# A change to a kernel

A Trainium2 kernel in raw Bass. Each change is traced through the code before it is run; then its result is given, and at the end why.

## The inputs

The reference program's inputs, by name, type and shape:

~~~text
x: float32 [4, 1024, 256]
ctx_768: float32 [4, 64, 192]
L0_xattn_Wq1: float32 [256, 1024]
L0_xattn_Wk1: float32 [256, 1024]
L0_xattn_Wv1: float32 [256, 1024]
L0_xattn_Wo1: float32 [1024, 256]
L0_xattn_bo1: float32 [256]
L0_xattn_Wq2: float32 [256, 1024]
L0_xattn_Wk2: float32 [192, 1024]
L0_xattn_Wv2: float32 [192, 1024]
L0_xattn_Wo2: float32 [1024, 256]
L0_xattn_bo2: float32 [256]
L0_xattn_Wp: float32 [256, 2048]
L0_xattn_bp: float32 [2048]
L0_xattn_W2: float32 [1024, 256]
L0_xattn_b2: float32 [256]
L0_xattn_g1: float32 [256]
L0_xattn_be1: float32 [256]
L0_xattn_g2: float32 [256]
L0_xattn_be2: float32 [256]
L0_xattn_g3: float32 [256]
L0_xattn_be3: float32 [256]
~~~

## The kernel

This version passes the check below. Parts that the changes do not touch are left out, as marked.

~~~python
from collections import namedtuple
from contextlib import ExitStack
import concourse.bass as bass
from concourse import mybir
from concourse.alu_op_type import AluOpType as ALU
F32 = mybir.dt.float32
F32R = mybir.dt.float32r
ACT = mybir.ActivationFunctionType
AX = mybir.AxisListType
PART = 128
BANK = 512
EPS = 1e-5
SEMAPHORES = """
    x_loaded0 x_loaded1 cols_loaded ctx_loaded wkv2_loaded0 wkv2_loaded1 wqk_loaded wv_loaded wq2_loaded wo2_loaded
    wo1_loaded rows_loaded bp_loaded keys2_stored values2_stored keys2_loaded values2_loaded wp_loaded w2_loaded
    xf_loaded0 xf_loaded1 xf_loaded2 xf_loaded3 x1_stored x2_stored y_stored
    const padded wqk_split wv_split ffn_split probs_added bias_added bias3_added scaled2 keys2_lo
    ctx_turned ctx_product wq2_turned keys2_product values2_product ln_turned qk_projected v_projected first_scored
    max_turned scored attended summed out1_product scored2 turned2 out2_product up_product down_product
    ctx_copied kv2_v keys2_v values2_v ln_stats ln_agg ln_rstd ln_rows ln_negated hT_full_v hT_lo split_lo row_max max_in
    sum_inverse oT_scaled x1_added x2_added soft_max soft_sub soft_sum soft_inverse p2T_v gated u_lo y_added
    ln_root ln_centred ln_rows_a hT_hi hT_full kv2_a wq2T_in keys2_a values2_a split_hi v_copied shift_in exponential oT_written sum_copied
    keys2_hi keys2_lo_v exp2_first exp2 p2T_a gelu u_hi values2_hi values2_lo
"""
Semaphores = namedtuple("Semaphores", SEMAPHORES.split())
class Waits:
    def __init__(self, engine):
        self.engine, self.seen = engine, {}
    def wait_ge(self, semaphore, value):
        if self.seen.get(semaphore.name, 0) < value:
            self.engine.wait_ge(semaphore, value)
            self.seen[semaphore.name] = value
def numbered(keys):
    return {key: i + 1 for i, key in enumerate(keys)}
def block_kernel(nc, x, ctx, Wq1, Wk1, Wv1, Wo1, bo1, Wq2, Wk2, Wv2, Wo2, bo2, Wp, bp, W2, b2,
                 g1, be1, g2, be2, g3, be3, out):
    B, N, DIM = x.shape
    M, CD = ctx.shape[1:]
    INNER = Wq1.shape[1]
    DH = 64
    HEADS = INNER // DH
    HB = HEADS // 2
    SCALE = DH ** -0.5
    FF = W2.shape[0]
    KT = DIM // PART
    PAIRS = HEADS // 2
    TILES = N // PART
    CHUNKS = N // BANK
    TPC = BANK // PART
    FT = FF // PART
    CREST = CD - PART
    NCH = B * CHUNKS
    GROUPS_B = PAIRS // 4
    GROUPS = B * GROUPS_B
    BC = PAIRS * CHUNKS
    NC = B * BC
    QB = BC * TILES // 4
    SPELLS = B * QB
    VRING = TILES + 4
    PROBS = 6
    PRING = PAIRS + 1
    NT = B * TILES
    ROUNDS = NC * TILES
    TERMS = ((0, 0), (0, 1), (1, 0))
    FIRST = ((0, 0),)
    stack = ExitStack()
    with stack:
        def sb(name, shape, dt=F32):
            return stack.enter_context(nc.sbuf_tensor(name, shape, dt))
        def ps(name, shape):
            return stack.enter_context(nc.psum_tensor(name, shape, F32))
        def overlay(*specs):
            with ExitStack() as scope:
                return [scope.enter_context(nc.sbuf_tensor(n, [PART, *shape], dt)) for n, shape, dt in specs]
        ident = sb("ident", [PART, PART])
        eps = sb("eps", [PART, 1])
        cols = sb("cols", [PART, 6, KT])
        bp_col = sb("bp_col", [PART, 2 * FT])
        rows = sb("rows", [PART, 3, DIM])
        xres = sb("xres", [PART, 2, TILES, DIM])
# ... lines 81 to 125 left out
        QF = 2 * FF // 4
        (wp0, wp1, wp2, wp3, _, crossB, w2, turned_lo0, turned_lo1, turned_lo2, _, valuesA_lo, valuesB_lo, probs2, crossA, probs0, probs1, turned0, turned1, nmax2, lsum2, rsum2,
         _, turned2, valuesA, valuesB, _) = overlay(
            *((f"wp{q}", [2, KT, 2, QF // 2], F32R) for q in range(4)),
# ... lines 130 to 141 left out
            ("turned_1", [PAIRS, PART], F32R),
            *((name, [2, HEADS], F32) for name in ("nmax2", "lsum2", "rsum2")),
            ("wqk_rest", [BANK - 6 * HEADS], F32),
            ("turned_2", [PAIRS, PART], F32R),
            ("valuesA", [PAIRS, DIM], F32R),
# ... lines 147 to 152 left out
        wp_in = (wp0_in, wp1_in, wp2_in, wp3_in)
        keys_hl, probs = (crossA, crossB), (probs0, probs1, probs2)
        values = ((valuesA, valuesA_lo), (valuesB, valuesB_lo))
        turned = ((turned0, turned_lo0), (turned1, turned_lo1), (turned2, turned_lo2))
# ... lines 157 to 167 left out
        SC = [ps(f"score{i}", [PART, 2 * BANK]) for i in range(2)]
        FS = ps("first_score", [PART, 2 * BANK])
        PV = ps("attn_out", [PART, BANK])
        PJ = ps("project", [PART, BANK])
        banks = {"S0a": SC[0][:, 0:BANK], "S0b": SC[0][:, BANK:], "S1a": SC[1][:, 0:BANK],
                 "S1b": SC[1][:, BANK:], "T0": FS[:, 0:BANK], "T1": FS[:, BANK:], "PV": PV[:, :], "PJ": PJ[:, :]}
        keys2_dram = nc.dram_tensor("keys2_all", (PART, B, KT * INNER), F32, kind="Internal").ap()
        values2_dram = nc.dram_tensor("values2_all", (PART, B // 2, PAIRS, 2, DIM), F32, kind="Internal").ap()
        x1_dram = nc.dram_tensor("x_middle1", (B - 1, PART, TILES, DIM), F32, kind="Internal").ap()
        x2_dram = nc.dram_tensor("x_middle2", (NCH // 2, PART, TPC, DIM), F32, kind="Internal").ap()
        s = Semaphores(*(stack.enter_context(nc.semaphore(name)) for name in Semaphores._fields))
# ... lines 179 to 182 left out
        ORDER = [0, B - 1, *range(1, B - 1)]
        FORDER = [(i + NCH // 2) % NCH for i in range(NCH)]
        TURNS = [(norm, i) for norm in (1, 2, 3) for i in range(NCH)]
        turn_of = {key: i for i, key in enumerate(TURNS)}
        ROWS_A = [(norm, i) for norm, i in TURNS if norm == 1 and i >= CHUNKS or norm == 2 and i < CHUNKS]
# ... lines 188 to 202 left out
        def rows_there(key):
            return ((s.ln_rows_a, TPC * rows_of_a[key]) if key in rows_of_a
                    else (s.ln_rows, TPC * rows_of_v[key]))
        def turned_by(key, k=KT - 1):
            return KT * turn_of[key] + k + 1
        def xf_loads(n):
            return n // 4 + (1 if n % 4 < CHUNKS else 0) - (1 if n >= NCH else 0)
        def weights_of(P):
            c = (P % PAIRS) * PART
            return slice(c, c + PART)
        CTX_BANKS = ("S0a", "S0b", "S1a", "S1b", "PV", "PJ")
        def ctx_there(n):
            return (s.kv2_a if n % 2 else s.kv2_v), n // 2 + 1
        def fold_banks(n):
            return CTX_BANKS[2 * n % 6], CTX_BANKS[2 * n % 6 + 1]
        PASSES = ((0, 6, 11, 17), (0, 9, 14, 19))
        def p_tile(R):
            n = R % PROBS
            return pT_first[:, n] if n < 4 else pT_more[:, n - 4]
        def next_norm(b, c):
            return (1, CHUNKS * (b + 1) + c) if b + 1 < B else (2, c)
        def first_pass(q):
            C = q // 2 + 1
            return [(C, 8 * (q % 2) + n) for n in range(8)] if C < NC else []
# ... lines 227 to 257 left out
        def quarters(q):
            C = q // 2 - 1
            if q == SPELLS - 2:
                return C, (0, 1, 2, 3)
            return (C, (2 * (q % 2), 2 * (q % 2) + 1)) if C >= 0 and q < SPELLS - 2 else (C, ())
        def v_slot(D, jt):
            return (TILES * D + jt) % VRING
        @block.tensor
        def _(e):
            need = Waits(e)
            free = dict.fromkeys(banks, ((s.const, 0),))
            first_used = [0]
            def bank_free(*names):
                for name in names:
                    for semaphore, value in free[name]:
                        need.wait_ge(semaphore, value)
            def turn_half(key, k, bank):
                need.wait_ge(*rows_there(key))
                need.wait_ge(s.const, 2)
                bank_free(bank)
                for j in range(TPC):
                    last = e.transpose(banks[bank][:, j * PART:(j + 1) * PART],
                                       xn[:, j, k * PART:(k + 1) * PART], ident[:, :])
                last.then_inc(s.ln_turned, 1)
                free[bank] = ((s.hT_lo, turned_by(key, k)),)
            def turn_norm(key, through=("T0", "T1")):
                for k, bank in enumerate(through):
                    turn_half(key, k, bank)
            def normed(key):
                need.wait_ge(s.hT_hi, turned_by(key))
                need.wait_ge(s.hT_lo, turned_by(key))
            def context_turn():
                for a in range(2):
                    for k, rows_k in ((0, PART), (1, CREST)):
                        bank = f"T{k}"
                        need.wait_ge(s.ctx_loaded, 16)
                        need.wait_ge(s.const, 2)
                        bank_free(bank)
                        e.transpose(banks[bank][0:rows_k, 0:PART], ctx_sb[:, a, k * PART:k * PART + rows_k],
                                    ident[:, :]).then_inc(s.ctx_turned, 1)
                        free[bank] = ((s.ctx_copied, 2 * a + k + 1),)
            def context_product(n):
                i, p = divmod(n, PAIRS)
                bank = CTX_BANKS[n % 6]
                need.wait_ge(s.ctx_copied, 4)
                need.wait_ge(s.padded, 2)
                need.wait_ge(wkv2_loaded[i], 32)
                bank_free(bank)
                for k in range(2):
                    last = e.matmul(banks[bank][:, 0:B * M], wkv2[:, i, k, p * PART:(p + 1) * PART], ctxT[:, k, :, :],
                                    start=(k == 0), stop=(k == 1))
                last.then_inc(s.ctx_product, 1)
                free[bank] = (ctx_there(n),)
            def turn_wq2():
                for k in range(KT):
                    for h in range(PAIRS // 4):
                        bank = f"T{(2 * k + h) % 2}"
                        need.wait_ge(s.wq2_loaded, 16)
                        bank_free(bank)
                        for j in range(4):
                            p = 4 * h + j
                            last = e.transpose(banks[bank][:, j * PART:(j + 1) * PART],
                                               wq2[:, k, p * PART:(p + 1) * PART], ident[:, :])
                        last.then_inc(s.wq2_turned, 1)
                        free[bank] = ((s.wq2T_in, 2 * k + h + 1),)
            def fold_keys(p):
                need.wait_ge(s.wq2T_in, 4)
                need.wait_ge(*ctx_there(p))
                bank_free(*fold_banks(p))
                for k in range(KT):
                    for head, bank in enumerate(fold_banks(p)):
                        r = slice(head * DH, (head + 1) * DH)
                        last = e.matmul(banks[bank][:, k * B * M:(k + 1) * B * M], wq2T[r, p, k * PART:(k + 1) * PART],
                                        kv2[r, 0, p, :], start=True, stop=True)
                last.then_inc(s.keys2_product, 1)
                for semaphore, bank in zip((s.keys2_v, s.keys2_a), fold_banks(p)):
                    free[bank] = ((semaphore, p + 1),)
            def fold_values(n):
                half, b2 = divmod(n, B // 2)
# ... lines 337 to 346 left out
                for semaphore, bank in zip((s.values2_v, s.values2_a), fold_banks(n + PAIRS)):
                    free[bank] = ((semaphore, n + 1),)
            def project_qk(P, u, bank="PJ"):
                kind, c = (1 if u < 2 else 0), u % 2
                need.wait_ge(s.wqk_split, 2 * (P + 1))
                normed((1, P // PAIRS * CHUNKS + c))
                bank_free(bank)
                for i, (w, h) in enumerate(TERMS):
                    for k in range(KT):
                        last = e.matmul(banks[bank], wqk[:, P % 2, w, kind, k, :],
                                        hT[:, h, k, c * BANK:(c + 1) * BANK],
                                        start=(i == k == 0), stop=(i == 2 and k == KT - 1))
                last.then_inc(s.qk_projected, 1)
                free[bank] = ((s.split_lo, qk_of[P, u]),)
            def project_v(D, jt, bank="PJ"):
                need.wait_ge(s.wv_split, 2 * (D + 1))
                normed((1, D // GROUPS_B * CHUNKS + jt // TPC))
                bank_free(bank)
                for i, (h, w) in enumerate(TERMS):
                    for k in range(KT):
                        last = e.matmul(banks[bank], hT[:, h, k, jt * PART:(jt + 1) * PART], wv[:, w, k, :],
                                        start=(i == k == 0), stop=(i == 2 and k == KT - 1))
                last.then_inc(s.v_projected, 1)
                free[bank] = ((s.v_copied, TILES * D + jt + 1),)
            def first_score(C, i):
                P, c, t, half, head = C // CHUNKS, C % CHUNKS, i // 4, i // 2 % 2, i % 2
# ... lines 373 to 384 left out
            def pass_free():
                need.wait_ge(s.row_max, first_used[0])
            def turn_max(C, bank="PJ"):
                need.wait_ge(s.max_in, TPC * (C + 1))
                need.wait_ge(s.const, 2)
                bank_free(bank)
                for t in range(TPC):
                    last = e.transpose(banks[bank][:, t * PART:(t + 1) * PART], maxima[:, C % 2, t, :], ident[:, :])
                last.then_inc(s.max_turned, 1)
                free[bank] = ((s.shift_in, C + 1),)
            def score(R, part, head):
                C, jt = R // TILES, R % TILES
# ... lines 397 to 407 left out
                else:
                    need.wait_ge(s.shift_in, C + 1)
                    need.wait_ge(s.const, 8)
                    e.matmul(bank, pick[r, :], shift[r, C % 2, :], start=False, stop=True).then_inc(s.scored, 1)
                    free[f"S{R % 2}" + "ab"[head]] = ((s.exponential, R + 1),)
            def attend(R):
                C, jt = R // TILES, R % TILES
# ... lines 415 to 424 left out
                if jt == TILES - 1:
                    free["PV"] = ((s.oT_written, C + 1),)
            def sum_keys(C, bank="PJ"):
                need.wait_ge(s.probs_added, (TILES - 1) * (C + 1))
                need.wait_ge(s.const, 5)
                bank_free(bank)
                for head in range(2):
                    last = e.matmul(banks[bank][head * DH:(head + 1) * DH, :], ones[:, :], acc[:, C % 2, head, :],
                                    start=True, stop=True)
                last.then_inc(s.summed, 1)
                free[bank] = ((s.sum_copied, C + 1),)
            def out1(b, t, bank="PJ"):
                need.wait_ge(s.oT_scaled, BC * (b + 1) - (1 if t < TPC else 0))
                need.wait_ge(s.wo1_loaded, 16)
                bank_free(bank)
                for p in range(PAIRS):
                    last = e.matmul(banks[bank][:, 0:DIM], oT[:, (PAIRS * b + p) % PRING, t * PART:(t + 1) * PART],
                                    wo1[:, p, :], start=(p == 0), stop=(p == PAIRS - 1))
                last.then_inc(s.out1_product, 1)
                free[bank] = ((s.x1_added, TILES * b + t + 1),)
            def whole_array(jobs):
                if jobs:
                    pass_free()
                for job in jobs:
                    if job[0] == "qk":
                        project_qk(*job[1:])
                    elif job[0] == "v":
                        project_v(*job[1:])
                    elif job[0] == "max":
                        turn_max(*job[1:])
                    elif job[0] == "out1":
                        out1(*job[1:])
                    else:
                        turn_half(*job[1:])
            def score2(i):
                j, half_n = i // TILES, i // TPC % 2
                for half in range(2):
                    bank = f"S{i % 2}" + "ab"[half]
                    normed((2, i // TPC))
                    need.wait_ge(s.keys2_hi, KT * (j + 1))
                    if j:
                        need.wait_ge(s.keys2_lo, KT * j)
                    else:
                        need.wait_ge(s.keys2_lo_v, KT)
                    bank_free(bank)
                    for n, (h, w) in enumerate(TERMS):
                        for k in range(KT):
                            last = e.matmul(banks[bank], hT[:, h, k, i % TILES * PART:(i % TILES + 1) * PART],
                                            keys_hl[j % 2][:, w, k, half * BANK:(half + 1) * BANK],
                                            start=(n == k == 0), stop=(n == 2 and k == KT - 1))
                    last.then_inc(s.scored2, 1)
                free[f"S{i % 2}a"] = ((s.exp2_first, i + 1),)
                free[f"S{i % 2}b"] = ((s.soft_sub, i + 1),)
            def turn2(i):
                for half in range(2):
                    bank = f"T{half}"
                    need.wait_ge(s.scaled2, i + 1)
                    bank_free(bank)
                    for j in range(4):
                        p = half * 4 + j
                        last = e.transpose(banks[bank][:, j * PART:(j + 1) * PART],
                                           probs[i % 3][:, p * PART:(p + 1) * PART], ident[:, :])
                    last.then_inc(s.turned2, 1)
                    free[bank] = ((s.p2T_v, 2 * i + half + 1),)
            def out2(i):
                bank, j = ("PJ", "PV")[i % 2], i // TILES
                need.wait_ge(s.p2T_a, 2 * i + 2)
                need.wait_ge(s.values2_hi, 2 * (j + 1))
                bank_free(bank)
                for n, (w, v) in enumerate(TERMS):
                    if w:
                        need.wait_ge(s.p2T_v, 2 * i + 2)
                    if v:
                        need.wait_ge(s.values2_lo, 2 * (j + 1))
                    for p in range(PAIRS):
                        last = e.matmul(banks[bank][:, 0:DIM], turned[i % 3][w][:, p, :], values[j % 2][v][:, p, :],
                                        start=(n == p == 0), stop=(n == 2 and p == PAIRS - 1))
                last.then_inc(s.out2_product, 1)
                free[bank] = ((s.x2_added, i + 1),)
            def ffn_up(c, f):
                i = c * FT + f
                q, o = f * 4 // FT, f % (FT // 4) * PART
                for which, bank in ((1, ("S0a", "S1a")[f % 2]), (0, ("S0b", "S1b")[f % 2])):
                    normed((3, c))
                    need.wait_ge(s.ffn_split, 4 * (q + 1))
                    bank_free(bank)
                    for term, (w, h) in enumerate(TERMS):
                        for k in range(KT):
                            last = e.matmul(banks[bank], wp[q][:, w, k, which, o:o + PART],
                                            hT[:, h, k, (c % 2) * BANK:(c % 2 + 1) * BANK],
                                            start=(term == k == 0), stop=(term == 2 and k == KT - 1))
                    last.then_inc(s.up_product, 1)
                    free[bank] = ((s.gelu if which else s.gated, i + 1),)
            def ffn_down(c, j):
                bank = ("PV", "PJ")[j % 2]
                need.wait_ge(s.u_hi, FT * (c + 1))
                need.wait_ge(s.u_lo, FT * (c + 1))
                need.wait_ge(s.ffn_split, 16)
                bank_free(bank)
                for i, (o, h) in enumerate(TERMS):
                    for f in range(FT):
                        last = e.matmul(banks[bank][:, 0:DIM], uT[c % 2][:, o, f, j * PART:(j + 1) * PART],
                                        w2[:, h, f, :], start=(i == f == 0), stop=(i == 2 and f == FT - 1))
                last.then_inc(s.down_product, 1)
                free[bank] = ((s.y_added, TPC * c + j + 1),)
            context_turn()
            for n in range(2 * PAIRS):
# ... lines 532 to 593 left out
        def _(e):
            need = Waits(e)
            def ln_stats(src, mv_of, key):
                n, slot = stat_of[key], key[1] % TILES
                need.wait_ge(s.ln_agg, n - TILES if n > TILES else 0)
                e.bn_stats(stats[:, slot, :], src).then_inc(s.ln_stats, 1)
                need.wait_ge(s.ln_stats, n)
                e.bn_aggr(mv_of, stats[:, slot, :]).then_inc(s.ln_agg, 1)
            def stats1(b, t):
                need.wait_ge(x_loaded[b % 2], 16 * (b // 2 + 1))
                ln_stats(xres[:, b % 2, t, :], mv1[:, t, :], (1, TILES * b + t))
            def ln_inverse(rs, root):
                need.wait_ge(s.ln_root, root_of[root])
                e.reciprocal(rs, sd[:, 0:rs.shape[-1]]).then_inc(s.ln_rstd, 1)
            def negate_means(mv, b):
                need.wait_ge(s.ln_turned, KT * CHUNKS * b)
                e.tensor_scalar(negmean[:, :], mv, -1.0, None, ALU.mult).then_inc(s.ln_negated, 1)
            def ln_rows(key, root, src, mv, rs, slots=range(TPC)):
                need.wait_ge(s.ln_rstd, root)
                need.wait_ge(s.ln_turned, KT * turn_of[key])
                for j in slots:
                    e.tensor_scalar(xn[:, j, :], src(j), mv[:, j, 0:1], rs[:, j:j + 1],
                                    ALU.subtract, ALU.mult).then_inc(s.ln_rows, 1)
            def norm1(i):
                t0 = i * TPC
                ln_rows((1, i), root_of[1, 0], lambda j: xres[:, 0, t0 + j, :], mv1[:, t0:t0 + TPC], rs1[:, t0:t0 + TPC])
            def norm2(i, slots):
                t0 = TILES * ORDER[i // CHUNKS] + TPC * (i % CHUNKS)
                need.wait_ge(xf_loaded[i % 4], 16 * xf_loads(i))
                ln_rows((2, i), root2[i], lambda j: xf[:, i % 4, j, :], mv2[:, t0:t0 + TPC], rs2[:, t0:t0 + TPC], slots)
            def norm3(i, slots=range(TPC)):
                t0 = TPC * FORDER[i]
                need.wait_ge(xf_loaded[i % 4], 16 * xf_loads(NCH + i))
                ln_rows((3, i), root_of[3, int(t0 >= NT - TILES)], lambda j: xf[:, i % 4, j, :], mv3[:, t0:t0 + TPC],
                        rs3[:, t0:t0 + TPC], slots)
            def turn_half(key, k, bank):
                hi, lo = (hT[:, w, k, key[1] % 2 * BANK:(key[1] % 2 + 1) * BANK] for w in range(2))
                need.wait_ge(s.hT_hi, turned_by(key, k))
                if (key, k) in full_v:
                    need.wait_ge(s.cols_loaded, 96)
                    which = key[0] - 1
                    e.tensor_scalar(banks[bank], banks[bank], cols[:, 2 * which, k:k + 1],
                                    cols[:, 2 * which + 1, k:k + 1], ALU.mult, ALU.add).then_inc(s.hT_full_v, 1)
                    need.wait_ge(s.hT_full_v, full_v[key, k])
                else:
                    need.wait_ge(s.hT_full, full_a[key, k])
                e.tensor_tensor(lo, banks[bank], hi.bitcast(F32), ALU.subtract).then_inc(s.hT_lo, 1)
            def turn_norm(key, through=("T0", "T1")):
                for k, bank in enumerate(through):
                    turn_half(key, k, bank)
            def context_turn():
                bpt = PART // M
                for a in range(2):
                    for k, rows_k in ((0, PART), (1, CREST)):
                        need.wait_ge(s.ctx_turned, 2 * a + k + 1)
                        e.tensor_copy(ctxT[0:rows_k, k, a * bpt:(a + 1) * bpt, :],
                                      banks[f"T{k}"][0:rows_k, 0:PART].rearrange("p (b m) -> p b m", b=bpt)
                                      ).then_inc(s.ctx_copied, 1)
            def context_product(n):
                if n % 2 == 0:
                    need.wait_ge(s.ctx_product, n + 1)
                    e.tensor_copy(kv2[:, n // PAIRS, n % PAIRS, :], banks[CTX_BANKS[n % 6]][:, 0:B * M]
                                  ).then_inc(s.kv2_v, 1)
            def fold_keys(p):
                need.wait_ge(s.keys2_product, p + 1)
                need.wait_ge(s.ctx_product, 2 * PAIRS)
                e.tensor_scalar(keys2[:, :, :, p * PART:p * PART + DH],
                                banks[fold_banks(p)[0]].rearrange("p (k b m) -> p b k m", k=KT, b=B), SCALE, None, ALU.mult
                                ).then_inc(s.keys2_v, 1)
            def fold_values(n):
                half, b2 = divmod(n, B // 2)
                need.wait_ge(s.values2_product, n + 1)
                need.wait_ge(s.keys2_product, PAIRS)
                e.tensor_copy(values2[:, b2, 2 * half:2 * half + 2, 0, :],
                              banks[fold_banks(n + PAIRS)[0]].rearrange("p (o n) -> p o n", o=2)).then_inc(s.values2_v, 1)
            def split_qk(P, u, bank="PJ"):
                kind, c = (1 if u < 2 else 0), u % 2
                span = slice(c * BANK, (c + 1) * BANK)
                need.wait_ge(s.split_hi, qk_of[P, u])
                hi, lo = (qk[P % 2][:, 2 * kind + w, span] for w in range(2))
                e.scalar_tensor_tensor(lo, banks[bank], SCALE if kind == 0 else 1.0, hi.bitcast(F32),
                                       ALU.mult, ALU.subtract).then_inc(s.split_lo, 1)
            def row_max(C, i):
                t, half, head = i // 4, i // 2 % 2, i % 2
                need.wait_ge(s.first_scored, 4 * TPC * C + i + 1)
                need.wait_ge(s.max_in, max(TPC * C + t - 1, 0))
                e.tensor_reduce(nmax[:, t % 2, half, head:head + 1], FS[:, head * BANK:(head + 1) * BANK], AX.X, ALU.max,
                                negate=True).then_inc(s.row_max, 1)
            def gather_max(C, t):
                need.wait_ge(s.row_max, 4 * (TPC * C + t + 1))
                need.wait_ge(s.max_turned, max(C - 1, 0))
                need.wait_ge(s.const, 8)
                e.tensor_reduce(maxima[:, C % 2, t, :].rearrange("p (h n) -> p h n", h=2)[:, :, 0],
                                nmax[:, t % 2].rearrange("p i h -> p h i"), AX.X, ALU.min).then_inc(s.max_in, 1)
            def invert_sums(C, quarter):
                part = slice(quarter * BANK // 4, (quarter + 1) * BANK // 4)
                need.wait_ge(s.sum_copied, C + 1)
                need.wait_ge(s.oT_scaled, C)
                e.reciprocal(inv[:, part], sums[:, part]).then_inc(s.sum_inverse, 1)
            def out1(b, t, bank="PJ"):
                need.wait_ge(s.out1_product, TILES * b + t + 1)
                need.wait_ge(s.bias_added, bias_of[1, TILES * b + t])
                e.tensor_tensor(xres[:, b % 2, t, :], banks[bank][:, 0:DIM], xres[:, b % 2, t, :], ALU.add
                                ).then_inc(s.x1_added, 1)
                need.wait_ge(s.x1_added, TILES * b + t + 1)
                ln_stats(xres[:, b % 2, t, :], mv2[:, TILES * b + t, :], (2, TILES * b + t))
            def whole_array(jobs):
                for job in jobs:
                    if job[0] == "qk":
                        split_qk(*job[1:])
                    elif job[0] == "out1":
                        out1(*job[1:])
                    elif job[0] == "ln":
                        turn_half(*job[1:])
            def split_keys(k, half):
                hi, lo = (keys_hl[0][:, w, k, half * BANK:(half + 1) * BANK] for w in range(2))
                need.wait_ge(s.keys2_hi, k + 1)
                last = e.tensor_tensor(lo, lo.bitcast(F32), hi.bitcast(F32), ALU.subtract)
                if half:
                    last.then_inc(s.keys2_lo_v, 1)
            def soften2(i):
                P3 = probs[i % 3][:, :].rearrange("p (h m) -> p h m", h=HEADS)
                need.wait_ge(s.exp2, i + 1)
                e.tensor_reduce(lsum2[:, i % 2, HB:], P3[:, HB:], AX.X, ALU.add).then_inc(s.soft_sum, 1)
                need.wait_ge(s.soft_sum, i + 1)
                need.wait_ge(s.scaled2, max(i - 1, 0))
                e.reciprocal(rsum2[:, i % 2, :], lsum2[:, i % 2, :]).then_inc(s.soft_inverse, 1)
            def exponential2(i):
                s3 = SC[i % 2][:, :].rearrange("p (h m) -> p h m", h=HEADS)
                P3 = probs[i % 3][:, :].rearrange("p (h m) -> p h m", h=HEADS)
                nm = nmax2[:, i % 2, :]
                need.wait_ge(s.scored2, 2 * i + 2)
                if i >= 2:
                    need.wait_ge(s.exp2, i - 1)
                    need.wait_ge(s.soft_sub, i - 1)
                e.tensor_reduce(nm, s3, AX.X, ALU.max, negate=True).then_inc(s.soft_max, 1)
                if i % TPC in (2, 3) and CHUNKS <= i // TPC + 1 < NCH:
                    turn_half((2, i // TPC + 1), i % TPC - 2, ("PJ", "PV")[i % 2])
                need.wait_ge(s.soft_max, i + 1)
                need.wait_ge(s.turned2, 2 * (i - 2) if i >= 3 else 0)
                need.wait_ge(s.max_turned, NC)
                if i == 2:
                    need.wait_ge(s.oT_scaled, NC)
                e.tensor_tensor(P3[:, HB:], s3[:, HB:], nm[:, HB:].unsqueeze(2).to_broadcast([PART, HB, M]), ALU.add
                                ).then_inc(s.soft_sub, 1)
            def turn2(i):
                need.wait_ge(s.attended, ROUNDS)
                need.wait_ge(s.summed, NC)
                need.wait_ge(s.out2_product, max(i - 2, 0))
                for half in range(2):
                    hi, lo = (part[:, 4 * half:4 * half + 4, :].rearrange("p j n -> p (j n)") for part in turned[i % 3])
                    need.wait_ge(s.p2T_a, 2 * i + half + 1)
                    e.tensor_tensor(lo, banks[f"T{half}"], hi.bitcast(F32), ALU.subtract).then_inc(s.p2T_v, 1)
            def out2(i):
                need.wait_ge(s.out2_product, i + 1)
                need.wait_ge(s.bias_added, bias_of[2, i])
                rows_of = xf[:, i // TPC % 4, i % TPC, :]
                e.tensor_tensor(rows_of, banks[("PJ", "PV")[i % 2]][:, 0:DIM], rows_of, ALU.add
                                ).then_inc(s.x2_added, 1)
                need.wait_ge(s.x2_added, i + 1)
                ln_stats(rows_of, mv3[:, i, :], (3, i))
            def ffn_up(c, f):
                i = c * FT + f
                need.wait_ge(s.up_product, 2 * i + 2)
                need.wait_ge(s.gelu, i + 1)
                need.wait_ge(s.u_hi, i - 2 if i >= 3 else 0)
                need.wait_ge(s.u_lo, i - 2 if i >= 3 else 0)
                e.scalar_tensor_tensor(u_full[:, i % 3, :], banks[("S0b", "S1b")[f % 2]], bp_col[:, f:f + 1],
                                       gate[:, i % 4, :], ALU.add, ALU.mult).then_inc(s.gated, 1)
                need.wait_ge(s.u_hi, i + 1)
                need.wait_ge(s.gated, i + 1)
                need.wait_ge(s.down_product, TPC * (c - 1) if c >= 2 else 0)
                e.tensor_tensor(uT[c % 2][:, 1, f, :], u_full[:, i % 3, :], uT[c % 2][:, 0, f, :].bitcast(F32),
                                ALU.subtract).then_inc(s.u_lo, 1)
            def ffn_down(c, j):
                need.wait_ge(s.down_product, TPC * c + j + 1)
                need.wait_ge(s.bias3_added, c + 1)
                e.tensor_tensor(xf[:, c % 4, j, :], banks[("PV", "PJ")[j % 2]][:, 0:DIM], xf[:, c % 4, j, :],
                                ALU.add).then_inc(s.y_added, 1)
            e.memset(wkv2[CREST:PART, :, 1, :], 0.0).then_inc(s.padded, 1)
            e.memset(ctxT[CREST:PART, 1, :, :], 0.0).then_inc(s.padded, 1)
# ... lines 775 to 855 left out
        def _(e):
            need = Waits(e)
            def ln_root(var, root, stat):
                need.wait_ge(s.ln_agg, stat_of[stat])
                need.wait_ge(s.const, 3)
                need.wait_ge(s.ln_rstd, root_of[root] - 1)
                e.activation(sd[:, 0:var.shape[-1]], var, ACT.Sqrt, bias=eps[:, 0:1]).then_inc(s.ln_root, 1)
            def norm_rows(key, src, rs, t0):
                need.wait_ge(s.ln_negated, root_of[key[0], key[1] // CHUNKS] - 1 if key[0] == 1 else B)
                need.wait_ge(s.ln_rstd, root_of[key[0], key[1] // CHUNKS])
                need.wait_ge(s.ln_turned, KT * turn_of[key])
                n = TPC * (rows_of_a[key] - 1)
                for j in range(TPC):
                    e.activation(xn[:, j, :], src(j), ACT.Identity, bias=negmean[:, t0 + j:t0 + j + 1]
                                 ).then_inc(s.ln_centred, 1)
                for j in range(TPC):
                    need.wait_ge(s.ln_centred, n + j + 1)
                    e.activation(xn[:, j, :], xn[:, j, :], ACT.Copy, scale=rs[:, t0 + j:t0 + j + 1]
                                 ).then_inc(s.ln_rows_a, 1)
            def norm1(i):
                b, t0 = i // CHUNKS, i % CHUNKS * TPC
                norm_rows((1, i), lambda j: xres[:, b % 2, t0 + j, :], rs1, t0)
            def norm2(i):
                t0 = TPC * i
                need.wait_ge(xf_loaded[i % 4], 16 * xf_loads(i))
                norm_rows((2, i), lambda j: xf[:, i % 4, j, :], rs2, t0)
# ... lines 882 to 896 left out
            def turn_half(key, k, bank):
                which, c = key[0] - 1, key[1] % 2
                g, b = cols[:, 2 * which, k:k + 1], cols[:, 2 * which + 1, k:k + 1]
                need.wait_ge(s.ln_turned, turned_by(key, k))
                need.wait_ge(s.cols_loaded, 96)
                hT_free(key)
                e.activation(hT[:, 0, k, c * BANK:(c + 1) * BANK], banks[bank], ACT.Identity, bias=b, scale=g
                             ).then_inc(s.hT_hi, 1)
                if (key, k) in full_a:
                    need.wait_ge(s.hT_hi, turned_by(key, k))
                    e.activation(banks[bank], banks[bank], ACT.Identity, bias=b, scale=g).then_inc(s.hT_full, 1)
            def turn_norm(key, through=("T0", "T1")):
                for k, bank in enumerate(through):
                    turn_half(key, k, bank)
            def context_product(n):
                if n % 2:
                    need.wait_ge(s.ctx_product, n + 1)
                    e.copy(kv2[:, n // PAIRS, n % PAIRS, :], banks[CTX_BANKS[n % 6]][:, 0:B * M]).then_inc(s.kv2_a, 1)
            def turn_wq2():
                for k in range(KT):
                    for h in range(PAIRS // 4):
                        need.wait_ge(s.wq2_turned, 2 * k + h + 1)
                        e.copy(wq2T[:, 4 * h:4 * h + 4, k * PART:(k + 1) * PART],
                               banks[f"T{(2 * k + h) % 2}"].rearrange("p (j n) -> p j n", j=4)).then_inc(s.wq2T_in, 1)
            def fold_keys(p):
                need.wait_ge(s.keys2_product, p + 1)
                need.wait_ge(s.ctx_product, 2 * PAIRS)
                e.activation(keys2[:, :, :, p * PART + DH:(p + 1) * PART],
                             banks[fold_banks(p)[1]].rearrange("p (k b m) -> p b k m", k=KT, b=B), ACT.Copy, scale=SCALE
                             ).then_inc(s.keys2_a, 1)
            def fold_values(n):
                half, b2 = divmod(n, B // 2)
                need.wait_ge(s.values2_product, n + 1)
                need.wait_ge(s.keys2_product, PAIRS)
                e.copy(values2[:, b2, 2 * half:2 * half + 2, 1, :],
                       banks[fold_banks(n + PAIRS)[1]].rearrange("p (o n) -> p o n", o=2)).then_inc(s.values2_a, 1)
            def split_qk(P, u, bank="PJ"):
                kind, c = (1 if u < 2 else 0), u % 2
                need.wait_ge(s.qk_projected, qk_of[P, u])
                if P >= 2:
                    need.wait_ge(s.scored, 4 * TILES * (P - 1))
                if P:
                    need.wait_ge(s.keys2_stored, 16)
                e.activation(qk[P % 2][:, 2 * kind, c * BANK:(c + 1) * BANK], banks[bank], ACT.Copy,
                             scale=SCALE if kind == 0 else 1.0).then_inc(s.split_hi, 1)
            def copy_v(D, jt, bank="PJ"):
                n = TILES * D + jt
                need.wait_ge(s.v_projected, n + 1)
                need.wait_ge(s.values2_product, PAIRS // 2 * (B // 2))
                if D:
                    need.wait_ge(s.keys2_stored, 16)
                if n >= VRING:
                    D0, jt0 = divmod(n - VRING, TILES)
                    need.wait_ge(s.attended, (4 * CHUNKS * (D0 + 1) - 1) * TILES + jt0 + 1)
                e.copy(vT[:, v_slot(D, jt), :], banks[bank]).then_inc(s.v_copied, 1)
            def copy_shift(C, bank="PJ"):
                need.wait_ge(s.max_turned, C + 1)
                need.wait_ge(s.scored, max(2 * TILES * (C - 1), 0))
                e.copy(shift[:, C % 2, :], banks[bank]).then_inc(s.shift_in, 1)
            def exponential(R):
                need.wait_ge(s.scored, 2 * R + 2)
                need.wait_ge(s.values2_product, PAIRS // 2 * (B // 2))
                if R >= PROBS:
                    before = R - PROBS
                    need.wait_ge(s.attended, before + 1)
                    need.wait_ge(s.probs_added, (TILES - 1) * (before // TILES) + max(before % TILES, 1))
                e.activation(p_tile(R).rearrange("p h n -> p (h n)"), SC[R % 2][:, :], ACT.Exp
                             ).then_inc(s.exponential, 1)
            def write_oT(C):
                P, c = C // CHUNKS, C % CHUNKS
                need.wait_ge(s.attended, TILES * (C + 1))
                need.wait_ge(s.values2_stored, 16)
                if P >= PRING:
                    b = (P - PRING) // PAIRS
                    need.wait_ge(s.out1_product, TILES * b + TPC * (c + 1))
                e.copy(oT[:, P % PRING, c * BANK:(c + 1) * BANK], PV[:, :]).then_inc(s.oT_written, 1)
            def copy_sums(C, bank="PJ"):
                need.wait_ge(s.summed, C + 1)
                need.wait_ge(s.sum_inverse, 4 * C)
                e.copy(sums[:, :], banks[bank]).then_inc(s.sum_copied, 1)
            def whole_array(jobs):
                for job in jobs:
                    if job[0] == "qk":
                        split_qk(*job[1:])
                    elif job[0] == "v":
                        copy_v(*job[1:])
                    elif job[0] == "max":
                        copy_shift(*job[1:])
                    elif job[0] == "ln":
                        turn_half(*job[1:])
            def split_keys(j, k):
                hi, lo = (keys_hl[j % 2][:, w, k, :] for w in range(2))
                need.wait_ge(s.keys2_loaded, 16 * (j + 1))
                e.copy(hi, lo.bitcast(F32)).then_inc(s.keys2_hi, 1)
            def split_values(j, half):
                hi, lo = (part[:, 4 * half:4 * half + 4, :] for part in values[j % 2])
                need.wait_ge(s.values2_loaded, 32 * (j + 1))
                if j == 1:
                    need.wait_ge(s.out1_product, NT)
                e.copy(hi, lo.bitcast(F32)).then_inc(s.values2_hi, 1)
            def exponential2(i):
                s3 = SC[i % 2][:, :].rearrange("p (h m) -> p h m", h=HEADS)
                P3 = probs[i % 3][:, :].rearrange("p (h m) -> p h m", h=HEADS)
                nm, ls = nmax2[:, i % 2, :], lsum2[:, i % 2, :]
                need.wait_ge(s.soft_max, i + 1)
                need.wait_ge(s.turned2, 2 * (i - 2) if i >= 3 else 0)
                need.wait_ge(s.scored, 2 * ROUNDS)
                need.wait_ge(s.max_turned, NC)
                if i == 2:
                    need.wait_ge(s.oT_scaled, NC)
                need.wait_ge(s.soft_inverse, max(i - 1, 0))
                for h in range(HB):
                    last = e.activation(P3[:, h], s3[:, h], ACT.Exp, bias=nm[:, h:h + 1], accum_out=ls[:, h:h + 1])
                last.then_inc(s.exp2_first, 1)
                need.wait_ge(s.soft_sub, i + 1)
                e.activation(probs[i % 3][:, BANK:], probs[i % 3][:, BANK:], ACT.Exp).then_inc(s.exp2, 1)
            def turn2(i):
                need.wait_ge(s.out2_product, max(i - 2, 0))
                for half in range(2):
                    need.wait_ge(s.turned2, 2 * i + half + 1)
                    e.copy(turned[i % 3][0][:, 4 * half:4 * half + 4, :].rearrange("p j n -> p (j n)"),
                           banks[f"T{half}"]).then_inc(s.p2T_a, 1)
            def ffn_up(c, f):
                i = c * FT + f
                need.wait_ge(s.up_product, 2 * i + 1)
                need.wait_ge(s.bp_loaded, 16)
                need.wait_ge(s.out2_product, NT - TILES)
                need.wait_ge(s.gated, i - 3 if i >= 4 else 0)
                e.activation(gate[:, i % 4, :], banks[("S0a", "S1a")[f % 2]], ACT.Gelu,
                             bias=bp_col[:, FT + f:FT + f + 1]).then_inc(s.gelu, 1)
                need.wait_ge(s.gated, i + 1)
                need.wait_ge(s.down_product, TPC * (c - 1) if c >= 2 else 0)
                need.wait_ge(s.out2_product, NT)
                e.copy(uT[c % 2][:, 0, f, :], u_full[:, i % 3, :]).then_inc(s.u_hi, 1)
            for n in range(2 * PAIRS):
                context_product(n)
            ln_root(mv1[:, :, 1], (1, 0), (1, TILES - 1))
            turn_wq2()
            for c in range(CHUNKS):
                turn_norm((1, c))
                for p in range(PAIRS // 2):
                    fold_keys(PAIRS // 2 * c + p)
            for u, bank in zip((0, 2, 1, 3), CTX_BANKS):
                split_qk(0, u, bank)
            for n in range(PAIRS // 2 * (B // 2)):
                fold_values(n)
            for i in range(2 * TPC):
                copy_v(0, i, ("S0a", "S0b", "S1a", "S1b")[i % 4])
            copy_shift(0)
            for q in range(SPELLS):
                b, qb = q // QB, q % QB
                norm_chunk = norm1 if b + 1 < B else norm2
                exponential(4 * q)
# ... lines 1050 to 1093 left out
        def _(e):
            need = Waits(e)
            def split_weights(raw, hi, lo, semaphore, n):
                e.tensor_scalar(hi, raw, 1.0, 1.0, ALU.mult, ALU.mult).then_inc(semaphore, 1)
                need.wait_ge(semaphore, 2 * n + 1)
                e.tensor_tensor(lo, raw, hi.bitcast(F32), ALU.subtract).then_inc(semaphore, 1)
            def split_wqk(P):
                flat = "p i k n -> p (i k n)"
                need.wait_ge(s.wqk_loaded, 32 * (P + 1))
                need.wait_ge(s.qk_projected, 4 * (P - 1) if P >= 2 else 0)
                split_weights(raw_qk[:, :, :, :].rearrange(flat), wqk[:, P % 2, 0].rearrange(flat),
                              wqk[:, P % 2, 1].rearrange(flat), s.wqk_split, P)
            def split_wv(D):
                flat = "p k n -> p (k n)"
                need.wait_ge(s.wv_loaded, 16 * (D + 1))
                need.wait_ge(s.v_projected, TILES * D)
                split_weights(raw_v[:, :, :].rearrange(flat), wv[:, 0].rearrange(flat), wv[:, 1].rearrange(flat),
                              s.wv_split, D)
            def add_bias1(i):
                b, t0 = i // CHUNKS, i % CHUNKS * TPC
                for t in range(t0, t0 + TPC):
                    need.wait_ge(*rows_there((1, i)))
                    need.wait_ge(s.rows_loaded, 48)
                    e.tensor_tensor(xres[:, b % 2, t, :], xres[:, b % 2, t, :], rows[:, 0, :], ALU.add
                                    ).then_inc(s.bias_added, 1)
            def add_bias2(i, slots):
                for j in slots:
                    need.wait_ge(*rows_there((2, i)))
                    e.tensor_tensor(xf[:, i % 4, j, :], xf[:, i % 4, j, :], rows[:, 1, :], ALU.add
                                    ).then_inc(s.bias_added, 1)
            def add_bias3(i):
                need.wait_ge(*rows_there((3, i)))
                need.wait_ge(s.rows_loaded, 48)
                e.tensor_tensor(xf[:, i % 4], xf[:, i % 4], rows[:, 2:3, :].to_broadcast([PART, TPC, DIM]), ALU.add
                                ).then_inc(s.bias3_added, 1)
            def add_probs(R):
                C, jt = R // TILES, R % TILES
                total = acc[:, C % 2]
                need.wait_ge(s.exponential, R + 1)
                if jt == 1:
                    need.wait_ge(s.keys2_stored, 16)
                    need.wait_ge(s.summed, max(C - 1, 0))
                    e.tensor_tensor(total, p_tile(R - 1), p_tile(R), ALU.add).then_inc(s.probs_added, 1)
                else:
                    need.wait_ge(s.probs_added, (TILES - 1) * C + jt - 1)
                    e.tensor_tensor(total, total, p_tile(R), ALU.add).then_inc(s.probs_added, 1)
            def scale_oT(C):
                there = oT[:, C // CHUNKS % PRING, C % CHUNKS * BANK:(C % CHUNKS + 1) * BANK]
                need.wait_ge(s.sum_inverse, 4 * (C + 1))
                need.wait_ge(s.oT_written, C + 1)
                e.tensor_tensor(there, there, inv[:, :], ALU.mult).then_inc(s.oT_scaled, 1)
            def scale2(i):
                P3 = probs[i % 3][:, :].rearrange("p (h m) -> p h m", h=HEADS)
                need.wait_ge(s.soft_inverse, i + 1)
                e.tensor_tensor(P3, P3, rsum2[:, i % 2, :].unsqueeze(2).to_broadcast([PART, HEADS, M]), ALU.mult
                                ).then_inc(s.scaled2, 1)
            def split_keys(j, k, half):
                hi, lo = (keys_hl[j % 2][:, w, k, half * BANK:(half + 1) * BANK] for w in range(2))
                need.wait_ge(s.keys2_hi, KT * j + k + 1)
                last = e.tensor_tensor(lo, lo.bitcast(F32), hi.bitcast(F32), ALU.subtract)
                if half:
                    last.then_inc(s.keys2_lo, 1)
            def split_values(j, half):
                hi, lo = (part[:, 4 * half:4 * half + 4, :] for part in values[j % 2])
                need.wait_ge(s.values2_hi, 2 * j + half + 1)
                e.tensor_tensor(lo, lo.bitcast(F32), hi.bitcast(F32), ALU.subtract).then_inc(s.values2_lo, 1)
            def split_ffn(n):
                q, f4 = n // 2, FT // 4
                need.wait_ge(s.wp_loaded, 16 * 8)
                need.wait_ge(s.w2_loaded, 16)
                if n % 2:
                    part = slice(q * f4, (q + 1) * f4)
                    split_weights(w2_in[:, 1, part], w2[:, 0, part], w2[:, 1, part], s.ffn_split, n)
                else:
                    split_weights(wp_in[q][:, 1], wp[q][:, 0], wp[q][:, 1], s.ffn_split, n)
# ... lines 1169 to 1220 left out
        def _(e):
            need = Waits(e)
            def load_x(b):
                e.dma_start(xres[:, b % 2], x[b].rearrange("(t p) d -> p t d", p=PART)).then_inc(x_loaded[b % 2], 16)
            def load_wqk(P):
                need.wait_ge(s.wqk_split, 2 * P)
                for i, w in enumerate((Wq1, Wk1)):
                    e.dma_start(raw_qk[:, i], w.rearrange("(k p) n -> p k n", p=PART)[:, :, weights_of(P)]
                                ).then_inc(s.wqk_loaded, 16)
            def load_wv(D):
                c = D % GROUPS_B * BANK
                need.wait_ge(s.wv_split, 2 * D)
                e.dma_start(raw_v[:, :, :], Wv1.rearrange("(k p) n -> p k n", p=PART)[:, :, c:c + BANK]
                            ).then_inc(s.wv_loaded, 16)
            def load_keys2(j):
                need.wait_ge(s.keys2_stored, 16)
                e.dma_start(keys_hl[j % 2][:, 1].bitcast(F32).rearrange("p k n -> p (k n)"),
                            keys2_dram[:, ORDER[j]]).then_inc(s.keys2_loaded, 16)
            def load_values2(j):
                b2, half = divmod(ORDER[j], 2)
                need.wait_ge(s.values2_stored, 16)
                need.wait_ge(s.values2_hi, 2 * j)
                for head in range(2):
                    e.dma_start(values[j % 2][1][head * DH:(head + 1) * DH, :, :].bitcast(F32),
                                values2_dram[half * M:(half + 1) * M, b2, :, head, :]).then_inc(s.values2_loaded, 16)
            def load_x1(i):
                b = ORDER[i // CHUNKS]
                need.wait_ge(s.x1_stored, 16 * (B - 1))
                e.dma_start(xf[:, i % 4], x1_dram[b, :, i % CHUNKS * TPC:(i % CHUNKS + 1) * TPC, :]
                            ).then_inc(xf_loaded[i % 4], 16)
# ... lines 1251 to 1264 left out
            for i, v in enumerate((bo1, bo2, b2)):
                e.dma_start(rows[:, i, :], v.rearrange("(a n) -> a n", a=1).to_broadcast([PART, DIM])
                            ).then_inc(s.rows_loaded, 16)
            load_wqk(1)
# ... lines 1269 to 1335 left out
_NAMES = ["x", "ctx_768"] + ["L0_xattn_" + n for n in (
    "Wq1 Wk1 Wv1 Wo1 bo1 Wq2 Wk2 Wv2 Wo2 bo2 Wp bp W2 b2 g1 be1 g2 be2 g3 be3").split()]
def kernel(**inputs):
# ... lines 1339 to 1344 left out
    for name in _NAMES:
        a = np.ascontiguousarray(inputs[name])
        arrays[f"in_{name}"] = a
        args.append(nc.dram_tensor(f"in_{name}", a.shape, mb.dt.from_np(a.dtype), kind="ExternalInput").ap())
    shape = inputs["x"].shape
    args.append(nc.dram_tensor("out_x", shape, mb.dt.float32, kind="ExternalOutput").ap())
# ... lines 1351 to 1354 left out
~~~

## The check

Each version is built for the chip and then run in the instruction-level simulator with its race detector on. The run must end, and the outputs must be finite and agree with the reference within bounds. A version can fail by a data race, a semaphore race, a deadlock, NaN or inf, wrong values, a read of memory that it has not written, or a refusal by the build. The simulator fills memory that was never written with NaN and refuses most reads of bytes that still belong to an earlier tile.

## Change 1, to the kernel above

~~~diff
--- before.py
+++ after.py
@@ -39,7 +39,7 @@
     INNER = Wq1.shape[1]
     DH = 64
     HEADS = INNER // DH
-    HB = HEADS // 2
+    HB = 3 * HEADS // 8
     SCALE = DH ** -0.5
     FF = W2.shape[0]
     KT = DIM // PART
@@ -473,7 +473,7 @@
                                             keys_hl[j % 2][:, w, k, half * BANK:(half + 1) * BANK],
                                             start=(n == k == 0), stop=(n == 2 and k == KT - 1))
                     last.then_inc(s.scored2, 1)
-                free[f"S{i % 2}a"] = ((s.exp2_first, i + 1),)
+                free[f"S{i % 2}a"] = ((s.exp2_first, i + 1), (s.soft_sub, i + 1))
                 free[f"S{i % 2}b"] = ((s.soft_sub, i + 1),)
             def turn2(i):
                 for half in range(2):
@@ -734,7 +734,7 @@
                 need.wait_ge(s.max_turned, NC)
                 if i == 2:
                     need.wait_ge(s.oT_scaled, NC)
-                e.tensor_tensor(P3[:, HB:], s3[:, HB:], nm[:, HB:].unsqueeze(2).to_broadcast([PART, HB, M]), ALU.add
+                e.tensor_tensor(P3[:, HB:], s3[:, HB:], nm[:, HB:].unsqueeze(2).to_broadcast([PART, HEADS - HB, M]), ALU.add
                                 ).then_inc(s.soft_sub, 1)
             def turn2(i):
                 need.wait_ge(s.attended, ROUNDS)
@@ -1009,7 +1009,7 @@
                     last = e.activation(P3[:, h], s3[:, h], ACT.Exp, bias=nm[:, h:h + 1], accum_out=ls[:, h:h + 1])
                 last.then_inc(s.exp2_first, 1)
                 need.wait_ge(s.soft_sub, i + 1)
-                e.activation(probs[i % 3][:, BANK:], probs[i % 3][:, BANK:], ACT.Exp).then_inc(s.exp2, 1)
+                e.activation(P3[:, HB:], P3[:, HB:], ACT.Exp).then_inc(s.exp2, 1)
             def turn2(i):
                 need.wait_ge(s.out2_product, max(i - 2, 0))
                 for half in range(2):
~~~

### Trace

1. The hunks.
- Hunk 1: `HB` goes from `HEADS // 2` to `3 * HEADS // 8`. It moves the head split of `SC[i % 2]`, `probs`, `nmax2` and `lsum2` between ScalarE and VectorE.
- Hunk 2: `free["S{i%2}a"]` in `score2` gains `(s.soft_sub, i + 1)`.
- Hunk 3: the broadcast in VectorE `exponential2` becomes `[PART, HEADS - HB, M]`.
- Hunk 4: the second ScalarE Exp runs on `P3[:, HB:]` instead of `probs[i % 3][:, BANK:]`.

2. Numbers. `turn2` transposes `p = half * 4 + j` for two halves, so there are 8 blocks of 128 columns, and `turned` has `PAIRS` blocks. Hence PAIRS = 8 and HEADS = 16. `SC` is `[PART, 2 * BANK]`, 1024 fp32 columns, split with `h=HEADS`, so M = 64. Old HB = 8 gave the split at column 512 = BANK, which agrees with the old `[:, BANK:]`. New HB = 48 // 8 = 6 puts the split at column 384. A bank holds 512 fp32 values, so `S?a` is columns 0..511 (heads 0..7) and `S?b` is columns 512..1023 (heads 8..15).

3. Shapes and operands, hunks 3 and 4. `P3[:, 6:]` and `s3[:, 6:]` are [128, 10, 64], and `nm[:, 6:]` broadcasts to [128, 10, 64]. They match. The add has one PSUM tensor input, `s3`, and one SBUF input, which is legal for VectorE. Its PSUM read now spans two banks; the printed `tensor_reduce(nm, s3, ...)` spans both, and the Trainium skill, Advanced Engine Details and Errata, states that trn2 allows one instruction to read several PSUM banks. The Exp is in place on a 3-D SBUF pattern of 640 contiguous columns. No refusal follows from these.

4. Coverage of values. ScalarE's loop `for h in range(HB)` writes `P3[:, 0..5]` and `ls[:, 0..5]` through `accum_out`. VectorE writes `P3[:, 6..15]`, ScalarE exponentiates these after `need.wait_ge(s.soft_sub, i + 1)`, and `soften2` sums `lsum2[:, i % 2, HB:]` after `need.wait_ge(s.exp2, i + 1)`. All 16 heads of `probs` and `lsum2` are written before `reciprocal` and `scale2` read them. The SBUF ranges of the two engines, columns 0..383 and 384..1023, are disjoint. The arithmetic is unchanged.

5. Hunk 2: can TensorE overwrite `S?a` while VectorE still reads heads 6 and 7? `score2(2)` reuses `S0a`. `bank_free` waits `exp2_first >= 1` and now `soft_sub >= 1`. In the middle, i = 9 waits for both to reach 8, the counts set by `score2(7)`. The last trip follows the same rule, and `ffn_up` takes the same `free` entries through `bank_free`. The write-after-read is closed by the added pair. Could the wait deadlock? Half 1 of the same `score2` call already waits `soft_sub >= i - 1` for `S?b`, and that increment depends on `scored2 >= 2(i-2)+2` and earlier work, not on half 0 of trip i. The wait only comes half a call earlier and forms no cycle.

6. Who reads bank `S?a` at once? For i = 0:
- VectorE: `tensor_reduce(nm, s3, ...).then_inc(s.soft_max, 1)`, then `need.wait_ge(s.soft_max, i + 1)`, then `tensor_tensor(P3[:, HB:], s3[:, HB:], ...)`, reading columns 384..1023 of `SC[0]`.
- ScalarE: `need.wait_ge(s.soft_max, i + 1)`, then six activations reading `s3[:, h]`, columns 0..383 of `SC[0]`.

Columns 384..511 lie in `S0a`, the bank ScalarE reads, on all 128 partitions and so in all four quadrants. Before the change VectorE's add read only `S?b`.

7. Is there a wait between these two readers? VectorE's add waits on `soft_max`, `turned2`, `max_turned` and, at i = 2, `oT_scaled`. It does not wait on `exp2_first`. Its `exp2` wait is `i - 1` for i >= 2, which covers trip i − 2 only. ScalarE's six activations wait on `soft_max`, `turned2`, `scored`, `max_turned`, `oT_scaled` and `soft_inverse >= i - 1`. Its `soft_sub >= i + 1` wait comes after the loop. So at i = 0 both are released by `soft_max = 1`, at i = 9 by `soft_max = 10` on `SC[1]`, and likewise on the last trip. The `turn_half` inserted on some trips only delays VectorE and carries no wait on these activations.

8. Does read against read matter? The Trainium skill, PSUM — Partial Sum Buffer, states that two engines on one bank and quadrant collide, a ScalarE read against a VectorE read included, even on disjoint columns; the hardware raises an error and the readers can get wrong data. The guard has to be by bank and quadrant, not by address. Here no semaphore supplies it.

9. The driver loops that call these functions are left out; the finding rests on the printed waits of the two `exponential2` functions.

10. Weighing. Shapes, coverage, and TensorE's reuse of the bank all close, and no semaphore count changes. What remains is the unordered pair of reads of `S{i%2}a` by ScalarE (heads 0..5) and VectorE (heads 6 and 7), present on every trip from i = 0. The uncertainty is whether the detector flags a read-read pair by bank. The forecast is a PSUM bank conflict, met at the first `exponential2`.

Verdict before the run: it fails with a data race (chance of passing: 17 in 100).

### Result

The version failed with a data race.

~~~text
PsumBankConflict: PSUM bank conflict (core 0): DVE READ(score0) and the earlier Activation READ(score0) both use PSUM bank 0, partitions 0-31, and nothing orders them: the earlier instruction is Activation instruction #1026 and engine DVE is only synchronized with Activation instructions through #1019.
Prior Instruction I-22296 : ACT Activation out=[dt.float32@probs0_set+320:[[1024, 128], [1, 64]], dt.float32@lsum2_set+5:[[32, 128], [1, 1]]] in=[dt.float32@score0_set+320:[[1024, 128], [1, 64]], dt.float32@nmax2_set+5:[[32, 128], [1, 1]], 1, 0] func=ActivationFunctionType.Exp  update:S[exp2_first]++1
Current Instruction I-17877 : DVE TensorTensor wait:S[max_turned]>=64 out=[dt.float32@probs0_set+384:[[1024, 128], [1, 640]]] in=[dt.float32@score0_set+384:[[1024, 128], [1, 640]], dt.float32@nmax2_set+6:[[32, 128], [1, 10], [0, 64]]] op=AluOpType.add  update:S[soft_sub]++1
~~~

## Trying a fix

Steps 6 and 7 found it: VectorE's add I-17877 reads `score0` from column 384, while ScalarE's I-22296 (#1026, head 5, column 320) reads bank 0; VectorE is synchronized only through #1019. One order is needed; moving ScalarE's existing `soft_sub` wait before its loop supplies it.

~~~diff
--- before.py
+++ after.py
@@ -1006,8 +1006,8 @@
                     need.wait_ge(s.oT_scaled, NC)
                 need.wait_ge(s.soft_inverse, max(i - 1, 0))
+                need.wait_ge(s.soft_sub, i + 1)
                 for h in range(HB):
                     last = e.activation(P3[:, h], s3[:, h], ACT.Exp, bias=nm[:, h:h + 1], accum_out=ls[:, h:h + 1])
                 last.then_inc(s.exp2_first, 1)
-                need.wait_ge(s.soft_sub, i + 1)
                 e.activation(P3[:, HB:], P3[:, HB:], ACT.Exp).then_inc(s.exp2, 1)
             def turn2(i):
~~~

Each ScalarE head read now follows VectorE's add of the same trip. The add never waits for that trip's `exp2_first`, and `score2` already waits for `soft_sub` on both banks, so no new cycle appears. No count changes. The remaining risk is in SBUF: VectorE now writes columns 384..511 of `probs` without ScalarE's `scored` wait, and the overlay there is left out. TensorE's order likely covers it. Chance of passing: 85 in 100.

The patched version passed the check.

The run confirms that ScalarE's reads after the same trip's add clear the check; the patched version was not run on a chip. The cure is real, but gives up the overlap of the six activations with that add. Splitting the add at column 512 could keep part of it. Hunk 2's `soft_sub` pair is now implied by `exp2_first`. That TensorE's order covers the overlay was a guess at left-out lines.

## Why change 1 failed

The rule comes from the Trainium skill, PSUM — Partial Sum Buffer: two engines must not touch one bank and quadrant at once, two reads of disjoint columns included. On silicon an overlap raises `PSUM_COLLISION`, and readers mostly get wrong data. Before the change, `HB = HEADS // 2` was 8, so the split fell on the bank boundary and the same two unordered reads had one bank each.

The trace in hindsight. Steps 6 to 8 decided it: step 6 placed columns 384..511 in ScalarE's bank, step 7 found no wait between the two readers, step 8 gave the rule. The message confirms the numbers of step 2 and settles the doubt of step 10: the detector flags a read-read pair by bank. `score0` with `probs0` fits trip i = 0. The first run stopped there. The patched version ran to the end, so the added `free` pair of step 5 brought no deadlock in it, with the driver loops that step 9 noted as left out. No second fault showed.

To carry over. When a change moves the column at which ScalarE and VectorE divide one PSUM tensor, convert the new split to banks of 512 fp32 columns. If both engines then reach one bank and quadrant, even only to read disjoint columns, look for semaphore waits, direct or through a chain, that order those two instructions; a wait that only holds back TensorE's next write does not.
